# A change to a kernel

A Trainium2 kernel in Tile for eight cores. Each change is traced through the code before it is run; then its result is given, and at the end why.

## The inputs

From the reference program:

~~~python
kernel_name = 'mk_vit_tower_d1_tok_img1024_r4_f737c2'
~~~

The reference program's inputs, by name, type and shape, before any split over the cores:

~~~text
x: bfloat16 [16, 3, 256, 256]
L0_tok_scharr: bfloat16 [2, 1, 3, 3]
L0_attn_w_in: bfloat16 [1336, 256]
L0_attn_w_out: bfloat16 [256, 512]
L0_attn_dt_bias: bfloat16 [8]
L0_attn_D: bfloat16 [8]
L0_ffn_shared_w1: bfloat16 [1024, 256]
L0_ffn_shared_w2: bfloat16 [256, 1024]
L0_ffn_experts_w1: bfloat16 [8, 1024, 256]
L0_ffn_experts_w2: bfloat16 [8, 256, 1024]
L0_ffn_gate_w: bfloat16 [8, 256]
~~~

## The kernel

This version passes the check below.

~~~python
from contextlib import ExitStack
import ml_dtypes
import numpy as np
import concourse.bass as bass
import concourse.tile as tile
from concourse import mybir
F32 = mybir.dt.float32
BF = mybir.dt.bfloat16
F16 = mybir.dt.float16
I32 = mybir.dt.int32
U32 = mybir.dt.uint32
ALU = mybir.AluOpType
ACTF = mybir.ActivationFunctionType
ALL = ("core_a", "core_b", "hbm")
GRAY = (0.2989, 0.587, 0.114)
EPS = 1e-5
MAGIC = 12582912.0
TWO_PI = 6.283185307179586
def input_shard_spec():
    return {
        "x": (ALL, None, None, None),
        "L0_ffn_experts_w1": (ALL, None, None),
        "L0_ffn_experts_w2": (ALL, None, None),
        "L0_ffn_shared_w1": (ALL, None),
        "L0_ffn_shared_w2": (None, ALL),
    }
def _const_table():
    k = np.arange(128)[:, None]
    m = np.arange(128)[None, :]
    bf = ml_dtypes.bfloat16
    ident = (k == m).astype(bf)
    s0 = (k == m - 1).astype(bf)
    s2 = (k == m + 1).astype(bf)
    tri = (k <= np.arange(256)[None, :]).astype(bf)
    c = np.zeros((128, 32), np.float32)
    c[:, 0:8] = np.arange(8)[None, :]
    c[:, 8] = EPS
    c[:, 9] = -0.5
    c[:, 10] = np.pi / 2
    c[:, 11] = 1.0
    for dx in range(3):
        for ch in range(3):
            c[dx * 3 + ch, 12 + dx] = 0.5 * GRAY[ch]
    c[:, 15] = np.where((np.arange(128) % 32) >= 8, -1.0, 0.0)
    c[:, 16:24] = np.arange(128)[:, None] + 1 + 128 * np.arange(8)[None, :]
    return np.concatenate([ident, s0, s2, tri, c.view(bf)], axis=1)
def _late_table():
    bf = ml_dtypes.bfloat16
    ones = np.ones((128, 128), bf)
    hsel = np.zeros((128, 2, 128), bf)
    for kg in range(2):
        for q in range(4):
            for j in (0, 8):
                hsel[q * 32 + j + kg * 4 + q, kg, :] = 1.0
    io = np.tile(np.arange(1, 513, dtype=np.float16)[None, :], (128, 1)).view(bf)
    return np.concatenate([ones, hsel.reshape(128, 256), io], axis=1)
def kernel(tc, ins, outs):
    nc = tc.nc
    out = outs[0]
    x = ins["x"]
    v, s, g, pe = nc.vector, nc.scalar, nc.gpsimd, nc.tensor
    ctab = nc.inline_tensor(_const_table(), name="ctab")
    ltab = nc.inline_tensor(_late_table(), name="ltab")
    NCOL = 4608
    ENG = mybir.EngineType
    order = {ENG.PE, ENG.Activation, ENG.DVE}
    with (
        tc.sbuf_pool(name="w", bufs=1) as wp,
        tc.sbuf_pool(name="sb", bufs=1) as sb,
        tc.sbuf_pool(name="rot", bufs=4) as rot,
        ExitStack() as late,
    ):
        early = ExitStack()
        ep_ = early.enter_context(tc.sbuf_pool(name="early", bufs=1))
        phA = ExitStack()
        psA = phA.enter_context(tc.psum_pool(name="psA", bufs=8))
        def ps(shape, dt=F32, name="mm"):
            return psA.tile(shape, dt, tag="mm", name=name)
        cb = sb.tile([128, 704], BF, name="cb")
        nc.sync.dma_start(out=cb[:], in_=ctab[:, :])
        scb = sb.tile([128, 18], BF, name="scb")
        scharr = ins["L0_tok_scharr"]
        nc.scalar.dma_start(out=scb[:], in_=scharr[:, :, :, :].flatten().partition_broadcast(128))
        hr = ep_.tile([9, 2, 2, 256], BF, name="hr")
        v.memset(hr[:], 0.0)
        s.preload_act_table_set("natural_log_exp_and_others")
        ident = cb[:, 0:128]
        S = [cb[:, 128:256], ident, cb[:, 256:384]]
        tri = cb[:, 384:640]
        cf = cb[:, 640:704].bitcast(F32)
        xt = ep_.tile([128, 2, 2, 3, 256], BF, name="xt")
        for lc in range(2):
            nc.sync.dma_start(
                out=xt[:, lc, :, :, :].rearrange("p b c d -> p (b c) d"),
                in_=x[:, :, lc * 128:(lc + 1) * 128, :].rearrange("b c p d -> p (b c) d"))
        gr = ep_.tile([128, 2, 2, 258], BF, name="gr")
        g.memset(gr[:], 0.0)
        for dx in range(3):
            lo, hi = max(0, 1 - dx), min(256, 257 - dx)
            for i in range(2):
                eng = nc.sync if i == 0 else g
                eng.dma_start(
                    out=hr[dx * 3:dx * 3 + 3, i, :, lo:hi],
                    in_=x[:, :, 127 + i, lo + dx - 1:hi + dx - 1].rearrange("b c d -> c b d"))
        win = ins["L0_attn_w_in"]
        wn = ep_.tile([128, 11, 256], BF, name="wn")
        nc.sync.dma_start(out=wn[:, 0:10, :], in_=win[0:1280, :].rearrange("(k p) d -> p k d", p=128))
        nc.sync.dma_start(out=wn[0:56, 10, :], in_=win[1280:1336, :])
        won = ep_.tile([128, 2, 512], BF, name="won")
        nc.sync.dma_start(out=won[:], in_=ins["L0_attn_w_out"].rearrange("(k p) e -> p k e", p=128))
        e1 = ep_.tile([128, 8, 256], BF, name="e1")
        nc.sync.dma_start(out=e1[:], in_=ins["L0_ffn_experts_w1"][0].rearrange("(k p) d -> p k d", p=128))
        s1 = ep_.tile([128, 256], BF, name="s1")
        nc.sync.dma_start(out=s1[:], in_=ins["L0_ffn_shared_w1"][:, :])
        s2 = ep_.tile([128, 2, 128], BF, name="s2")
        nc.sync.dma_start(out=s2[:], in_=ins["L0_ffn_shared_w2"].rearrange("(k p) e -> p k e", p=128))
        e2 = ep_.tile([128, 2, 1024], BF, name="e2")
        nc.sync.dma_start(out=e2[:], in_=ins["L0_ffn_experts_w2"][0].rearrange("(k p) e -> p k e", p=128))
        dtb = sb.tile([128, 8], BF, name="dtb")
        g.dma_start(out=dtb[:], in_=ins["L0_attn_dt_bias"][:].partition_broadcast(128))
        dsk = sb.tile([128, 8], BF, name="dsk")
        g.dma_start(out=dsk[:], in_=ins["L0_attn_D"][:].partition_broadcast(128))
        lt = sb.tile([128, 896], BF, name="lt")
        nc.sync.dma_start(out=lt[:], in_=ltab[:, :])
        ones = lt[:, 0:128]
        hsel = lt[:, 128:384]
        io1 = lt[:, 384:896].bitcast(F16)
        gwn = sb.tile([8, 256], BF, name="gwn")
        nc.sync.dma_start(out=gwn[:], in_=ins["L0_ffn_gate_w"][:, :])
        bia = sb.tile([128, 56], F32, name="bia")
        uT = ep_.tile([128, 2, 2, 258], BF, name="uT")
        h = sb.tile([128, 2, 2, 256], F32, name="h")
        hf = h[:].rearrange("p b l d -> p (b l) d")
        u = ep_.tile([128, 4, 256], BF, name="u")
        winT = ep_.tile([128, 2, 1336], BF, name="winT")
        winD = ep_.tile([128, 2, 512], BF, name="winD")
        wrep = ep_.tile([128, 2, 2, 4, 32], BF, name="wrep")
        wou = sb.tile([128, 4, 256], BF, name="wou")
        gwT = sb.tile([128, 2, 8], BF, name="gwT")
        mine = ep_.tile([128, NCOL], BF, name="mine")
        g.memset(uT[:], 0.0)
        g.memset(bia[:], 0.0)
        def layernorm(src, dst, ts, tag, pw):
            n = len(ts)
            st = sb.tile([128, n, 6], F32, name=tag + "st")
            mv = sb.tile([128, n, 2], F32, name=tag + "mv")
            rs = sb.tile([128, n], F32, name=tag + "rs")
            for i, t in enumerate(ts):
                v.bn_stats(st[:, i, :], src[:, t, :])
            for i, t in enumerate(ts):
                v.bn_aggr(mv[:, i, :], st[:, i, :])
            if pw:
                v.tensor_scalar_add(rs[:], mv[:, :, 1], EPS)
                g.tensor_tensor(rs[:], rs[:], cf[:, 9:10].to_broadcast([128, n]), ALU.pow)
            else:
                s.activation(rs[:], mv[:, :, 1], ACTF.Ln, bias=cf[:, 8:9])
                s.activation(rs[:], rs[:], ACTF.Exp, scale=-0.5)
            for i, t in enumerate(ts):
                v.tensor_scalar(dst[:, t, :], src[:, t, :], mv[:, i, 0:1], rs[:, i:i + 1], ALU.subtract, ALU.mult)
        with tc.manual_schedule(engines=order):
            wu = ps([128, 512], name="wu")
            for _ in range(9):
                pe.matmul(wu[:], ident, cb[:, 0:512], start=True, stop=True)
            scf = sb.tile([128, 18], F32, name="scf")
            v.tensor_scalar_mul(scf[:], scb[:], 0.5)
            V = ep_.tile([128, 6, 128], BF, name="V")
            for i in range(6):
                o, dx = i // 3, i % 3
                s.activation(V[:, i, :], S[0], ACTF.Copy, scale=scf[:, o * 9 + dx:o * 9 + dx + 1])
            def taps(o):
                for dy in (1, 2):
                    for dx in range(3):
                        c = o * 9 + dy * 3 + dx
                        v.scalar_tensor_tensor(V[:, o * 3 + dx, :], S[dy], scf[:, c:c + 1], V[:, o * 3 + dx, :], ALU.mult, ALU.add)
            taps(0)
            hl = sb.tile([9, 4, 128], BF, name="hl")
            hs9 = sb.tile([9, 6, 3], F32, name="hs9")
            hs = sb.tile([9, 2, 3], F32, name="hs")
            g.memset(hl[:], 0.0)
            g.tensor_tensor(hs9[:], scb[0:9, :].rearrange("p (a x) -> p a x", x=3), cf[0:9, 12:15].unsqueeze(1).to_broadcast([9, 6, 3]), ALU.mult)
            hsf = hs[:].rearrange("p a b -> p (a b)")
            g.tensor_tensor(hsf, hs9[:, :, 0], hs9[:, :, 1], ALU.add)
            g.tensor_tensor(hsf, hsf, hs9[:, :, 2], ALU.add)
            for o in range(2):
                g.tensor_copy(hl[:, o * 2, 127:128], hs[:, o, 2:3])
                g.tensor_copy(hl[:, o * 2 + 1, 0:1], hs[:, o, 0:1])
            g.tensor_copy(bia[:, 0:8], dtb[:])
            t1s = []
            for lc in range(2):
                t1 = rot.tile([128, 2, 256], F32, tag="f5", name="t1")
                s.mul(t1[:], xt[:, lc, :, 0, :], GRAY[0])
                t1s.append(t1)
            for lc in range(2):
                t2 = rot.tile([128, 2, 256], F32, tag="f5", name="t2")
                eng = v
                eng.scalar_tensor_tensor(t2[:], xt[:, lc, :, 1, :], GRAY[1], t1s[lc][:], ALU.mult, ALU.add)
                v.scalar_tensor_tensor(gr[:, lc, :, 1:257], xt[:, lc, :, 2, :], GRAY[2], t2[:], ALU.mult, ALU.add)
                if lc == 0:
                    taps(1)
            def conv(lc):
                ep = []
                for o in range(2):
                    p = ps([128, 2, 256], name="e")
                    for dx in range(3):
                        pe.matmul(p[:], V[:, o * 3 + dx, :], gr[:, lc, :, dx:dx + 256], start=dx == 0, stop=False)
                    pe.matmul(p[:], hl[:, o * 2 + lc, :], hr[:, 1 - lc, :, :], start=False, stop=True)
                    ep.append(p)
                ab = rot.tile([128, 2, 256], F32, tag="f5", name="ab")
                s.activation(ab[:], ep[0][:], ACTF.Abs)
                ab2 = rot.tile([128, 2, 256], F32, tag="f5", name="ab2")
                s.activation(ab2[:], ep[1][:], ACTF.Abs)
                v.tensor_tensor(h[:, :, lc, :], ab[:], ab2[:], ALU.add)
            def win_T(kc, lo):
                p = ps([128, 1024], BF, name="tp")
                if lo:
                    for k in range(8):
                        pe.transpose(p[:, k * 128:(k + 1) * 128], wn[:, k, kc * 128:(kc + 1) * 128], ident)
                    if kc == 0:
                        s.copy(winT[:, kc, 0:1024], p[:])
                    else:
                        v.tensor_copy(winT[:, kc, 0:1024], p[:])
                    g.tensor_tensor(
                        winD[:, kc, :].rearrange("p (h e) -> p h e", h=8),
                        winT[:, kc, 512:1024].rearrange("p (h e) -> p h e", h=8),
                        dsk[:].unsqueeze(2).to_broadcast([128, 8, 64]), ALU.mult)
                    return
                for k in range(8, 10):
                    pe.transpose(p[:, (k - 8) * 128:(k - 7) * 128], wn[:, k, kc * 128:(kc + 1) * 128], ident)
                pe.transpose(p[:, 256:312], wn[0:56, 10, kc * 128:(kc + 1) * 128], ident[0:56, 0:56])
                if kc == 0:
                    s.copy(winT[:, kc, 1024:1296], p[:, 0:272])
                    s.mul(winT[:, kc, 1296:1304], p[:, 272:280], -1.0)
                    s.mul(winT[:, kc, 1304:1336], p[:, 280:312], -2.0)
                else:
                    v.tensor_copy(winT[:, kc, 1024:1296], p[:, 0:272])
                    v.tensor_scalar_mul(winT[:, kc, 1296:1304], p[:, 272:280], -1.0)
                    v.tensor_scalar_mul(winT[:, kc, 1304:1336], p[:, 280:312], -2.0)
                for i in range(2):
                    g.tensor_copy(wrep[:, kc, i, :, :], winT[:, kc, 1024 + i * 128:1056 + i * 128].unsqueeze(1).to_broadcast([128, 4, 32]))
            def u_T(lc):
                for kc in range(2):
                    p = ps([128, 256], BF, name="tp")
                    for b in range(2):
                        pe.transpose(p[:, b * 128:(b + 1) * 128], u[:, b * 2 + lc, kc * 128:(kc + 1) * 128], ident)
                    dst = uT[:, kc, :, 1 + lc * 128:129 + lc * 128]
                    pv = p[:].rearrange("p (b t) -> p b t", b=2)
                    if kc == 0:
                        s.copy(dst, pv)
                    else:
                        v.tensor_copy(dst, pv)
            tl = [e1[:, hc, kc * 128:(kc + 1) * 128] for kc in range(2) for hc in range(8)]
            tl += [e2[:, dc, hc * 128:(hc + 1) * 128] for hc in range(8) for dc in range(2)]
            tl += [s1[:, kc * 128:(kc + 1) * 128] for kc in range(2)]
            tl += [s2[:, dc, :] for dc in range(2)]
            def mine_T(i0, eng):
                n = min(8, 36 - i0)
                p = ps([128, 1024], BF, name="tp")
                for j in range(n):
                    pe.transpose(p[:, j * 128:(j + 1) * 128], tl[i0 + j], ident)
                if eng is s:
                    s.copy(mine[:, i0 * 128:(i0 + n) * 128], p[:, 0:n * 128])
                else:
                    v.tensor_copy(mine[:, i0 * 128:(i0 + n) * 128], p[:, 0:n * 128])
            def ln_stat(src, ts, tag):
                n = len(ts)
                st = sb.tile([128, n, 6], F32, name=tag + "st")
                mv = sb.tile([128, n, 2], F32, name=tag + "mv")
                rs = sb.tile([128, n], F32, name=tag + "rs")
                for i, t in enumerate(ts):
                    v.bn_stats(st[:, i, :], src[:, t, :])
                for i, t in enumerate(ts):
                    v.bn_aggr(mv[:, i, :], st[:, i, :])
                s.activation(rs[:], mv[:, :, 1], ACTF.Ln, bias=cf[:, 8:9])
                s.activation(rs[:], rs[:], ACTF.Exp, scale=-0.5)
                return mv, rs
            def ln_norm(src, dst, ts, mv, rs):
                for i, t in enumerate(ts):
                    v.tensor_scalar(dst[:, t, :], src[:, t, :], mv[:, i, 0:1], rs[:, i:i + 1], ALU.subtract, ALU.mult)
            conv(0)
            st0 = ln_stat(hf, (0, 2), "a0")
            conv(1)
            win_T(0, False)
            win_T(1, False)
            ln_norm(hf, u, (0, 2), *st0)
            u_T(0)
            st1 = ln_stat(hf, (1, 3), "a1")
            win_T(0, True)
            win_T(1, True)
            ln_norm(hf, u, (1, 3), *st1)
            u_T(1)
            mine_T(32, v)
            mine_T(0, s)
            psm = ps([128, 4, 56], name="psm")
            for t in range(4):
                b, lc = t // 2, t % 2
                for kc in range(2):
                    pe.matmul(psm[:, t, :], uT[:, kc, b, 1 + lc * 128:129 + lc * 128], winT[:, kc, 1280:1336], start=kc == 0, stop=kc == 1)
            vv = sb.tile([128, 4, 56], F32, name="vv")
            v.tensor_tensor(vv[:], psm[:], bia[:].unsqueeze(1).to_broadcast([128, 4, 56]), ALU.add)
            sp = sb.tile([128, 4, 56], F32, name="sp")
            v.scalar_tensor_tensor(sp[:], vv[:], -1.0, vv[:], ALU.mult, ALU.min)
            s.activation(sp[:], sp[:], ACTF.Exp)
            s.activation(sp[:], sp[:], ACTF.Ln, bias=1.0)
            def proj(lhs, m):
                p = ps([m, 2, 256], name="pj")
                for kc in range(2):
                    pe.matmul(p[:], lhs(kc), uT[:, kc, :, 1:257], start=kc == 0, stop=kc == 1)
                return p
            bcp = []
            for i in range(2):
                p = proj(lambda kc: wrep[:, kc, i, :, :].rearrange("p a b -> p (a b)"), 128)
                q = proj(lambda kc: winT[:, kc, 1056 + i * 128:1152 + i * 128], 96)
                bcp.append((p, q))
            mine_T(8, v)
            v.scalar_tensor_tensor(sp[:], vv[:], 0.0, sp[:], ALU.max, ALU.add)
            dt = sp[:, :, 0:8]
            v.scalar_tensor_tensor(sp[:, :, 8:16], sp[:, :, 8:16], 1e-4, dt, ALU.max, ALU.mult)
            ex = sb.tile([128, 4, 48], F32, name="ex")
            s.activation(ex[:], sp[:, :, 8:56], ACTF.Exp, scale=-1.0)
            abf = sb.tile([128, 4, 8], BF, name="abf")
            v.tensor_scalar_mul(abf[:], sp[:, :, 8:16], -1.0)
            al, tr, sg = ex[:, :, 0:8], ex[:, :, 8:16], ex[:, :, 16:48]
            inc_ = ep_.tile([128, 4, 8, 32], F16, name="inc_")
            th = sb.tile([128, 4, 32], F32, name="th")
            v.tensor_scalar_add(th[:], sg, -0.5)
            for hg in range(2):
                v.tensor_tensor(
                    inc_[:, :, hg * 4:hg * 4 + 4, :], th[:].unsqueeze(2).to_broadcast([128, 4, 4, 32]),
                    dt[:, :, hg * 4:hg * 4 + 4].unsqueeze(3).to_broadcast([128, 4, 4, 32]), ALU.mult)
            gam = sb.tile([128, 4, 8], F32, name="gam")
            v.tensor_tensor(gam[:], tr, dt, ALU.mult)
            bet = sb.tile([128, 4, 8], F32, name="bet")
            v.tensor_tensor(bet[:], dt, gam[:], ALU.subtract)
            v.tensor_tensor(bet[:], bet[:], al, ALU.mult)
            reps, rests = [], []
            for i, nm in enumerate("BC"):
                p, q = bcp[i]
                r = ep_.tile([128, 512], BF, name="rep" + nm)
                s.copy(r[:], p[:].rearrange("p b t -> p (b t)"))
                reps.append(r)
                rr = ep_.tile([96, 512], BF, name="rest" + nm)
                s.copy(rr[:], q[:].rearrange("p b t -> p (b t)"))
                rests.append(rr)
            brep, crep = reps
            brest, crest = rests
            s.preload_act_table_set("silu_and_others")
            pc = ps([128, 4, 8], name="pc")
            for t in range(4):
                lc = t % 2
                pe.matmul(pc[:, t, :], tri[:, 0:128], abf[:, t, :], start=True, stop=lc == 0)
                if lc == 1:
                    pe.matmul(pc[:, t, :], ones, abf[:, t - 1, :], start=False, stop=True)
            ncum = sb.tile([128, 4, 8], F32, name="ncum")
            abr = ep_.tile([128, 4, 128], BF, name="abr")
            g.memset(abr[:], 0.0)
            for t in range(4):
                for j in range(2):
                    g.tensor_copy(
                        abr[:, t, :].rearrange("p (q j) -> p q j", q=4)[:, :, j * 8:j * 8 + 8],
                        abf[:, t, :].unsqueeze(1).to_broadcast([128, 4, 8]))
            crow = ep_.tile([128, 512], BF, name="crow")
            def decay_rows():
                p = ps([128, 2, 256], name="cro")
                for b in range(2):
                    pe.matmul(p[:, b, :], abr[:, b * 2, :], tri, start=True, stop=True)
                    pe.matmul(p[:, b, 128:256], abr[:, b * 2 + 1, :], tri[:, 0:128], start=False, stop=False, skip_group_check=True)
                pf = p[:].rearrange("p b t -> p (b t)")
                chi = ep_.tile([128, 512], BF, name="chi")
                s.copy(chi[:], pf)
                return lambda: v.scalar_tensor_tensor(crow[:], chi[:], cf[:, 15:16], pf, ALU.mult, ALU.add)
            KT = ep_.tile([128, 2, 2, 512], BF, name="KT")
            QT = ep_.tile([128, 2, 2, 512], BF, name="QT")
            sz = ep_.tile([128, 4, 512], BF, name="sz")
            xb = ep_.tile([128, 4, 512], BF, name="xb")
            def theta_mm(gi):
                pt = ps([128, 2, 256], name="th")
                for b in range(2):
                    for lc in range(2):
                        lhs = inc_[:, b * 2 + lc, 4 * gi:4 * gi + 4, :].rearrange("p h r -> p (h r)")
                        pe.matmul(pt[:, b, lc * 128:256], lhs, tri[:, 0:256 - lc * 128], start=lc == 0, stop=lc == 0, skip_group_check=lc != 0)
                return pt[:].rearrange("p b t -> p (b t)")
            def zproj(k):
                p = proj(lambda kc: winT[:, kc, k * 128:(k + 1) * 128], 128)
                return lambda: s.activation(sz[:, k, :], p[:].rearrange("p b t -> p (b t)"), ACTF.Silu)
            def xproj(t, pool, tag, nb):
                b, lc = t // 2, t % 2
                px = pool.tile([128, 512], F32, tag=tag, name="px", bufs=nb)
                pxs = pool.tile([128, 512], F32, tag=tag, name="pxs", bufs=nb)
                for sh, p in ((1, px), (0, pxs)):
                    for kc in range(2):
                        pe.matmul(p[:], uT[:, kc, b, sh + lc * 128:sh + lc * 128 + 128], winT[:, kc, 512:1024], start=kc == 0, stop=kc == 1)
                def ev():
                    xa = rot.tile([128, 8, 64], BF, tag="xa", name="xa")
                    v.tensor_tensor(xa[:], px[:].rearrange("p (h e) -> p h e", h=8), gam[:, t, :].unsqueeze(2).to_broadcast([128, 8, 64]), ALU.mult)
                    xc = rot.tile([128, 8, 64], BF, tag="xa", name="xc")
                    v.tensor_tensor(xc[:], pxs[:].rearrange("p (h e) -> p h e", h=8), bet[:, t, :].unsqueeze(2).to_broadcast([128, 8, 64]), ALU.mult)
                    g.tensor_tensor(xb[:, t, :], xa[:].rearrange("p h e -> p (h e)"), xc[:].rearrange("p h e -> p (h e)"), ALU.add)
                return ev
            def rope_act(ptf):
                rr = rot.tile([128, 512], F32, tag="f5", name="rr")
                s.activation(rr[:], ptf, ACTF.Identity, bias=MAGIC)
                v.scalar_tensor_tensor(rr[:], rr[:], MAGIC, ptf, ALU.subtract, ALU.subtract)
                cs = rot.tile([128, 2, 512], BF, tag="cs", name="cs", bufs=2)
                ra = rot.tile([128, 512], F32, tag="f5", name="ra")
                return rr, ra, cs
            def rope_sin(gi, rr, ra, cs):
                s.activation(cs[:, 1, :], rr[:], ACTF.Sin, scale=-TWO_PI)
                s.activation(ra[:], rr[:], ACTF.Abs)
                s.activation(cs[:, 0, :], ra[:], ACTF.Sin, scale=-TWO_PI, bias=cf[:, 10:11])
                for i in (1, 0):
                    v.tensor_tensor(KT[:, gi, i, :], cs[:, i, :], brep[:], ALU.mult)
                    v.tensor_tensor(QT[:, gi, i, :], cs[:, i, :], crep[:], ALU.mult)
            r0 = rope_act(theta_mm(0))
            v.tensor_scalar_mul(ncum[:], pc[:], -1.0)
            x0 = xproj(0, psA, "mm", 8)
            x0()
            r1 = rope_act(theta_mm(1))
            dr = decay_rows()
            rope_sin(0, *r0)
            dr()
            z0 = zproj(0)
            z0()
            x1 = xproj(1, psA, "mm", 8)
            x1()
            z1 = zproj(1)
            rope_sin(1, *r1)
            z1()
            mine_T(16, v)
            x2 = xproj(2, psA, "mm", 8)
            x2()
            z2 = zproj(2)
            z2()
            z3 = zproj(3)
            z3()
            s.preload_act_table_set("natural_log_exp_and_others")
            mine_T(24, s)
            x3 = xproj(3, psA, "mm", 8)
            x3()
            p = ps([128, 1024], BF, name="tp")
            for k in range(4):
                for dc in range(2):
                    pe.transpose(p[:, k * 256 + dc * 128:k * 256 + (dc + 1) * 128], won[:, dc, k * 128:(k + 1) * 128], ident)
            v.tensor_copy(wou[:].rearrange("p k e -> p (k e)"), p[:])
            p = ps([128, 16], BF, name="tp")
            for kc in range(2):
                pe.transpose(p[:, kc * 8:(kc + 1) * 8], gwn[:, kc * 128:(kc + 1) * 128], ident[0:8, 0:8])
            v.tensor_copy(gwT[:].rearrange("p k e -> p (k e)"), p[:])
        pieces = ((4096, 4608), (0, 2048), (2048, 4096))
        parts = [wp.tile([128, 8, b_ - a_], BF, name="every%d" % a_) for a_, b_ in pieces]
        with tc.collective(replica_groups=[list(range(8))], shared_outs=[q[:] for q in parts], sems=3) as cc:
            for (a_, b_), q, sem in zip(pieces, parts, cc.sems):
                cc.remote_dma_broadcast_einops(q[:], mine[:, a_:b_], remote_sem=sem, repeat="R p f -> S p R f")
            for q, sem in zip(parts, cc.sems):
                cc.wait_inc(sem, 16, acquire=[q[:]])
        wsh, w1a, w2a = parts
        phA.close()
        phB = ExitStack()
        psB = phB.enter_context(tc.psum_pool(name="psB", bufs=1))
        def ps(shape, dt=F32, name="mm"):
            return psB.tile(shape, dt, tag="mm", name=name, bufs=1)
        gT = sb.tile([128, 4, 512], BF, name="gT")
        h2 = sb.tile([128, 4, 256], F32, name="h2")
        u2 = sb.tile([128, 4, 256], BF, name="u2")
        u2T = sb.tile([128, 2, 512], BF, name="u2T")
        lg = sb.tile([128, 4, 8], F32, name="lg")
        m8 = sb.tile([128, 4, 8], F32, name="m8")
        ix = sb.tile([128, 4, 8], U32, name="ix")
        ixf = sb.tile([128, 4, 2], F32, name="ixf")
        df = sb.tile([128, 4, 1], F32, name="df")
        gg = sb.tile([128, 4, 2], F32, name="gg")
        gb = sb.tile([128, 2, 4], BF, name="gb")
        oh = sb.tile([128, 2, 4, 8], F32, name="oh")
        sel = sb.tile([128, 4, 8], BF, name="sel")
        seq = [(b, pr) for b in range(2) for pr in range(4)]
        Es, Ms, pys = {}, {}, {}
        def stA(i):
            b, pr = seq[i]
            crs = [psB.tile([128, 256], F32, tag="cr", name="pcr", bufs=2) for _ in range(2)]
            for hh in range(2):
                hd = pr * 2 + hh
                ko, kg = (hd % 4) * 32, hd // 4
                pe.matmul(crs[hh][:], hsel[ko:ko + 32, kg * 128:kg * 128 + 128], crow[ko:ko + 32, b * 256:b * 256 + 256], start=True, stop=True)
            for hh in range(2):
                hd = pr * 2 + hh
                E = rot.tile([128, 384], BF, tag="E", name="E", bufs=4)
                s.activation(E[:, 0:256], crs[hh][:], ACTF.Exp, bias=ncum[:, b * 2, hd:hd + 1])
                s.activation(E[:, 256:384], crs[hh][:, 128:256], ACTF.Exp, bias=ncum[:, b * 2 + 1, hd:hd + 1])
                Es[i, hh] = E
        def stB(i):
            b, pr = seq[i]
            bt = b * 256
            reg = ((0, 256, bt, bt), (256, 384, bt + 128, bt + 128))
            pgs = []
            for hh in range(2):
                pg = psB.tile([128, 512], F32, tag="pg", name="pg", bufs=3)
                pgs.append(pg)
                for r, (p0, p1, s0, q0) in enumerate(reg):
                    pe.matmul(pg[:, p0:p1], brest[:, s0:s0 + 128], crest[:, q0:q0 + p1 - p0], start=r == 0, stop=r == 1, skip_group_check=True)
            for r, (p0, p1, s0, q0) in enumerate(reg):
                w = p1 - p0
                for i2 in range(2):
                    for hh in range(2):
                        hd = pr * 2 + hh
                        ko, kg = (hd % 4) * 32, hd // 4
                        pe.matmul(pgs[hh][:, p0:p1], KT[ko:ko + 32, kg, i2, s0:s0 + 128], QT[ko:ko + 32, kg, i2, q0:q0 + w], start=False, stop=False, skip_group_check=True)
            for hh in range(2):
                M = rot.tile([128, 384], BF, tag="M", name="M", bufs=4)
                v.scalar_tensor_tensor(M[:], Es.pop((i, hh))[:], 1.0, pgs[hh][:, 0:384], ALU.min, ALU.mult)
                md = M[:].rearrange("p (a t) -> p a t", a=3)[:, 0:3:2, :]
                g.affine_select(md, md, pattern=[[0, 2], [1, 128]], compare_op=ALU.is_ge, fill=0.0, base=0, channel_multiplier=-1)
                Ms[i, hh] = M
        def stC(i):
            b, pr = seq[i]
            gp = pr // 2
            if pr % 2 == 0:
                py = psB.tile([128, 2, 256], F32, tag="py", name="py", bufs=2)
                pys[b, gp] = py
                for gi in range(2):
                    for kc in range(2):
                        pe.matmul(py[:, gi, :], winD[:, kc, (gp * 2 + gi) * 128:(gp * 2 + gi + 1) * 128], uT[:, kc, b, 1:257], start=kc == 0 and gi == 0, stop=kc == 1, skip_group_check=gi == 1)
            py = pys[b, gp]
            gi = pr % 2
            for (c0, m0, sc) in ((128, 256, 1), (0, 0, 0)):
                for hh in range(2):
                    hd, ro = pr * 2 + hh, hh * 64
                    pe.matmul(py[ro:ro + 64, gi, c0:256], xb[:, b * 2 + sc, hd * 64:hd * 64 + 64], Ms[i, hh][:, m0:m0 + 256 - c0], start=False, stop=False, skip_group_check=True)
            if pr % 2 == 1:
                v.tensor_tensor(gT[:, gp * 2:gp * 2 + 2, b * 256:b * 256 + 256], py[:], sz[:, gp * 2:gp * 2 + 2, b * 256:b * 256 + 256], ALU.mult)
        def outp(b):
            po = ps([128, 2, 256], name="po")
            for lc in range(2):
                for k in range(4):
                    pe.matmul(po[:, lc, :], gT[:, k, b * 256 + lc * 128:b * 256 + lc * 128 + 128], wou[:, k, :], start=k == 0, stop=k == 3)
            v.tensor_tensor(h2[:, b * 2:b * 2 + 2, :], hf[:, b * 2:b * 2 + 2, :], po[:], ALU.add)
            layernorm(h2, u2, (b * 2, b * 2 + 1), "b%d" % b, b == 1)
        def u2tr(b):
            p = ps([128, 2, 2, 128], BF, name="tp")
            for kc in range(2):
                for lc in range(2):
                    pe.transpose(p[:, kc, lc, :], u2[:, b * 2 + lc, kc * 128:(kc + 1) * 128], ident)
            for kc in range(2):
                dst = u2T[:, kc, b * 256:b * 256 + 256]
                if kc == 0:
                    s.copy(dst, p[:, kc, :, :].rearrange("p l t -> p (l t)"))
                else:
                    v.tensor_copy(dst, p[:, kc, :, :].rearrange("p l t -> p (l t)"))
        def gate(b):
            tb = slice(b * 2, b * 2 + 2)
            pl = ps([128, 2, 8], name="pl")
            for lc in range(2):
                t = b * 2 + lc
                for kc in range(2):
                    pe.matmul(pl[:, lc, :], u2T[:, kc, t * 128:(t + 1) * 128], gwT[:, kc, :], start=kc == 0, stop=kc == 1)
            v.tensor_copy(lg[:, tb, :], pl[:])
            for t in (b * 2, b * 2 + 1):
                v.max(m8[:, t, :], lg[:, t, :])
            for t in (b * 2, b * 2 + 1):
                v.max_index(ix[:, t, :], m8[:, t, :], lg[:, t, :])
            v.tensor_copy(ixf[:, tb, :], ix[:, tb, 0:2])
            io8 = cf[:, 0:8].unsqueeze(1).to_broadcast([128, 2, 8])
            for k in range(2):
                v.tensor_tensor(oh[:, k, tb, :], io8, ixf[:, tb, k:k + 1].to_broadcast([128, 2, 8]), ALU.is_equal)
            v.tensor_tensor(sel[:, tb, :], oh[:, 0, tb, :], oh[:, 1, tb, :], ALU.add)
            v.tensor_tensor(df[:, tb, :], m8[:, tb, 0:1], m8[:, tb, 1:2], ALU.subtract)
        def gate2():
            s.activation(df[:], df[:], ACTF.Tanh, scale=0.5)
            v.tensor_scalar(gg[:, :, 0:1], df[:], 0.5, 0.5, ALU.mult, ALU.add)
            v.tensor_scalar(gg[:, :, 1:2], df[:], -0.5, 0.5, ALU.mult, ALU.add)
            v.tensor_copy(gb[:], gg[:].rearrange("p t k -> p k t"))
        def shared1(b, hc2, pool, **kw):
            p = pool.tile([128, 2, 256], F32, name="ph", **kw)
            for i in range(2):
                hc = hc2 * 2 + i
                for kc in range(2):
                    pe.matmul(p[:, i, :], wsh[:, hc, kc * 128:(kc + 1) * 128], u2T[:, kc, b * 256:b * 256 + 256], start=kc == 0, stop=kc == 1)
            s.activation(Hs[:, b, hc2 * 2:hc2 * 2 + 2, :], p[:], ACTF.Silu)
        def shared2(b, lcs, po):
            for lc in lcs:
                for hc in range(8):
                    pe.matmul(po[:, lc, :], Hs[:, b, hc, lc * 128:(lc + 1) * 128], wsh[:, hc, 256:512], start=hc == 0, stop=hc == 7)
        Hs = wp.tile([128, 2, 8, 256], BF, name="Hs")
        with tc.manual_schedule(engines=order):
            extra = {4: [lambda: outp(0)], 6: [lambda: u2tr(0)], 7: [lambda: gate(0)]}
            for i in range(-2, 8):
                if i + 2 < 8:
                    stA(i + 2)
                if 0 <= i + 1 < 8:
                    stB(i + 1)
                if i >= 0:
                    stC(i)
                    for f in extra.get(i, ()):
                        f()
            s.preload_act_table_set("silu_and_others")
            outp(1)
            for i in range(4):
                shared1(0, i, psB, tag="pg", bufs=3)
            u2tr(1)
            po0 = psB.tile([128, 2, 256], F32, tag="py", name="po0", bufs=2)
            shared2(0, (0,), po0)
            gate(1)
            shared2(0, (1,), po0)
            pp = ps([128, 5, 8], name="pp")
            for t in range(4):
                pe.matmul(pp[:, 4, :], ones, sel[:, t, :], start=t == 0, stop=t == 3)
            for t in range(4):
                for t2 in range(t + 1):
                    pe.matmul(pp[:, t, :], tri[:, 0:128] if t2 == t else ones, sel[:, t2, :], start=t2 == 0, stop=t2 == t)
            cnt = sb.tile([128, 8], F32, name="cnt")
            v.tensor_copy(cnt[:], pp[:, 4, :])
            cum = sb.tile([128, 8], F32, name="cum")
            v.tensor_tensor_scan(cum[:], cf[:, 11:12].to_broadcast([128, 8]), cnt[:], 0.0, ALU.mult, ALU.add)
            v.tensor_tensor(cum[:], cum[:], cnt[:], ALU.subtract)
            ci = sb.tile([1, 16], I32, name="ci")
            v.tensor_scalar_max(ci[:, 0:8], cnt[0:1, :], 1.0)
            v.tensor_copy(ci[:, 8:16], cum[0:1, :])
            sl = sb.tile([128, 4, 8], F32, name="sl")
            v.tensor_tensor(sl[:], pp[:, 0:4, :], sel[:], ALU.mult)
            gate2()
            v.tensor_tensor(h2[:, 0:2, :], h2[:, 0:2, :], po0[:], ALU.add)
            gs4 = sb.tile([128, 2, 4, 8], F32, name="gs4")
            gsl = sb.tile([128, 4, 8], F32, name="gsl")
            v.tensor_tensor(gsl[:], sl[:], cum[:].unsqueeze(1).to_broadcast([128, 4, 8]), ALU.add)
            for k in range(2):
                v.tensor_tensor(gs4[:, k, :, :], gsl[:], oh[:, k, :, :], ALU.mult)
            gs = sb.tile([128, 2, 4], F32, name="gs")
            v.reduce_sum(gs[:], gs4[:], axis=mybir.AxisListType.X)
            gsh = sb.tile([128, 2, 4], BF, name="gsh")
            v.tensor_copy(gsh[:], gs[:])
            gso = sb.tile([128, 2, 4], BF, name="gso")
            v.tensor_tensor(gso[:], gs[:], gsh[:], ALU.subtract)
        phB.close()
        early.close()
        lp = late.enter_context(tc.sbuf_pool(name="late", bufs=2))
        psC = late.enter_context(tc.psum_pool(name="psC", bufs=1))
        usel = lp.tile([128, 2, 2, 512], BF, name="usel", bufs=1)
        ystat = lp.tile([128, 2, 2, 512], BF, name="ystat", bufs=1)
        g.memset(ystat[:], 0.0)
        yc = lp.tile([128, 2, 1536], BF, name="yc", bufs=1)
        ysl = lp.tile([128, 8, 256], BF, name="ysl", bufs=1)
        RT = lp.tile([128, 2, 512], F16, name="RT", bufs=1)
        GT = lp.tile([128, 2, 512], BF, name="GT", bufs=1)
        PT = lp.tile([128, 8, 512], BF, name="PT", bufs=1)
        fin = lp.tile([128, 4, 256], BF, name="fin", bufs=1)
        why = "ci is clamped to 1..512 and its offsets to 0..1024 by construction"
        def regs(eng, lo, hi, plain, pair):
            vals = [nc.values_load(ci[0:1, e:e + 1], engines=(eng.engine,), min_val=1, max_val=512, skip_runtime_bounds_check_because=why) for e in range(lo, hi)]
            if plain:
                rr = [eng.shape_register(e) for e in range(lo, hi)]
                eng.move_shape(rr, [[(1, q)] for q in vals])
                for e in range(lo, hi):
                    nreg[plain, e] = rr[e - lo]
            if pair:
                rr = [eng.shape_register(8 + e) for e in range(lo, hi)]
                eng.move_shape(rr, [[(1, q), (512, 2)] for q in vals])
                for e in range(lo, hi):
                    nreg[pair, e] = rr[e - lo]
        nreg = {}
        with tc.manual_schedule(engines=order):
            regs(v, 0, 4, "v", None)
            for i in range(4):
                shared1(1, i, psC, tag="hp", bufs=2)
            def sel_P(e):
                vr = nreg["v", e]
                P = lp.tile([128, 4, 512], BF, name="P")
                for t in range(4):
                    v.tensor_scalar(P[:, t, :].shape_from_register(vr), io1.shape_from_register(vr), sl[:, t, e:e + 1], None, ALU.is_equal)
                return P
            def gather(e, P):
                pr, sr2 = nreg["pe", e], nreg["s2", e]
                us = psC.tile([128, 2, 512], F32, tag="us", name="us", bufs=1)
                for dc in range(2):
                    for t in range(4):
                        pe.matmul(us[:, dc, :].shape_from_register(pr), u2[:, t, dc * 128:(dc + 1) * 128], P[:, t, :].shape_from_register(pr), start=t == 0, stop=t == 3)
                s.activation(usel[:, e % 2, :, :].shape_from_register(sr2), us[:].shape_from_register(sr2), ACTF.Copy)
            def mid(e, hp, H):
                pr, sr2 = nreg["pe", e], nreg["s2", e]
                p = psC.tile([128, 2, 512], F32, tag="hp", name="hp", bufs=2)
                for hi in range(2):
                    hc = hp * 2 + hi
                    for kc in range(2):
                        pe.matmul(p[:, hi, :].shape_from_register(pr), w1a[:, e, kc * 1024 + hc * 128:kc * 1024 + (hc + 1) * 128],
                                  usel[:, e % 2, kc, :].shape_from_register(pr), start=kc == 0, stop=kc == 1)
                s.activation(H[:, hp * 2:hp * 2 + 2, :].shape_from_register(sr2), p[:].shape_from_register(sr2), ACTF.Silu)
            def back(e, H, py, dc):
                pr = nreg["pe", e]
                for hc in range(8):
                    pe.matmul(py[:, dc, :].shape_from_register(pr), w2a[:, e, hc * 256 + dc * 128:hc * 256 + (dc + 1) * 128],
                              H[:, hc, :].shape_from_register(pr), start=hc == 0, stop=hc == 7)
            def put(e, py):
                sr2 = nreg["s2", e]
                s.activation(ystat[:, e % 2, :, :].shape_from_register(sr2), py[:].shape_from_register(sr2), ACTF.Copy)
            def compact(e):
                off = nc.values_load(ci[0:1, 8 + e:9 + e], engines=(v.engine,), min_val=0, max_val=1024, skip_runtime_bounds_check_because=why)
                v.tensor_copy(yc[:, :, bass.ds(off, 512)], ystat[:, e % 2, :, :])
            def ptk(k):
                A = lp.tile([128, 2, 512], BF, name="A")
                v.tensor_scalar(A[:], RT[:], cf[:, 16 + k:17 + k], None, ALU.is_equal)
                v.tensor_tensor(A[:], A[:], GT[:], ALU.mult)
                g.tensor_tensor(PT[:, k, :], A[:, 0, :], A[:, 1, :], ALU.add)
            def newH():
                return lp.tile([128, 8, 512], BF, name="H")
            def newY():
                return psC.tile([128, 2, 512], F32, tag="yp", name="yp", bufs=1)
            P0 = sel_P(0)
            regs(pe, 0, 4, "pe", None)
            regs(pe, 4, 8, "pe", None)
            regs(s, 0, 4, None, "s2")
            gather(0, P0)
            po1 = newY()[:].rearrange("p a b -> p (a b)")[:, 0:512].rearrange("p (a b) -> p a b", a=2)
            shared2(1, (0, 1), po1)
            v.tensor_tensor(h2[:, 2:4, :], h2[:, 2:4, :], po1, ALU.add)
            regs(v, 4, 8, "v", None)
            H = {0: newH()}
            mid(0, 0, H[0])
            mid(0, 1, H[0])
            rt = newY()
            for k in range(2):
                for t in range(4):
                    pe.matmul(rt[:, k, t * 128:(t + 1) * 128], gsh[:, k, t:t + 1].to_broadcast([128, 128]), ident, start=True, stop=False)
                    pe.matmul(rt[:, k, t * 128:(t + 1) * 128], gso[:, k, t:t + 1].to_broadcast([128, 128]), ident, start=False, stop=True)
            P1 = sel_P(1)
            v.tensor_copy(RT[:], rt[:])
            mid(0, 2, H[0])
            mid(0, 3, H[0])
            gather(1, P1)
            regs(s, 4, 8, None, "s2")
            rg = newY()
            for k in range(2):
                for t in range(4):
                    pe.matmul(rg[:, k, t * 128:(t + 1) * 128], gb[:, k, t:t + 1].to_broadcast([128, 128]), ident, start=True, stop=True)
            v.tensor_copy(GT[:], rg[:])
            for e in range(1, 8):
                H[e] = newH()
                P2 = sel_P(e + 1) if e < 7 else None
                if e > 1:
                    compact(e - 2)
                ptk(e - 1)
                py = newY()
                mid(e, 0, H[e])
                mid(e, 1, H[e])
                back(e - 1, H[e - 1], py, 0)
                mid(e, 2, H[e])
                mid(e, 3, H[e])
                back(e - 1, H[e - 1], py, 1)
                put(e - 1, py)
                if P2 is not None:
                    gather(e + 1, P2)
            py = newY()
            back(7, H[7], py, 0)
            back(7, H[7], py, 1)
            compact(6)
            put(7, py)
            ptk(7)
            compact(7)
            for k4 in range(4):
                p = psC.tile([128, 512], BF, tag="hp", name="tp", bufs=2)
                for k in range(2):
                    for dc in range(2):
                        sl0 = (k4 * 2 + k) * 128
                        pe.transpose(p[:, k * 256 + dc * 128:k * 256 + (dc + 1) * 128], yc[:, dc, sl0:sl0 + 128], ident)
                dst = ysl[:, k4 * 2:k4 * 2 + 2, :].rearrange("p k d -> p (k d)")
                if k4 % 2 == 0:
                    s.copy(dst, p[:])
                else:
                    v.tensor_copy(dst, p[:])
            for tp in range(2):
                acc = psC.tile([128, 2, 256], F32, tag=("us", "yp")[tp], name="acc", bufs=1)
                for ti in range(2):
                    t = tp * 2 + ti
                    for k in range(8):
                        pe.matmul(acc[:, ti, :], PT[:, k, t * 128:(t + 1) * 128], ysl[:, k, :], start=k == 0, stop=k == 7)
                v.tensor_tensor(fin[:, tp * 2:tp * 2 + 2, :], h2[:, tp * 2:tp * 2 + 2, :], acc[:], ALU.add)
        allo = lp.tile([128, 8, 1024], BF, name="allo", bufs=1)
        with tc.collective(replica_groups=[list(range(8))], shared_outs=[allo[:]], sems=1) as cc:
            (recv,) = cc.sems
            inc = cc.remote_dma_broadcast_einops(allo[:], fin[:].rearrange("p t d -> p (t d)"), remote_sem=recv, repeat="R p f -> S p R f")
            cc.wait_inc(recv, inc, acquire=[allo[:]])
        for r in range(8):
            eng = nc.sync if r % 2 == 0 else nc.scalar
            eng.dma_start(
                out=out[2 * r:2 * r + 2, :, :].rearrange("b (l p) d -> p b l d", p=128),
                in_=allo[:, r, :].rearrange("p (b l d) -> p b l d", b=2, l=2),
            )
~~~

## The check

Each version is built for the chip and then run in the instruction-level simulator with its race detector on. The run must end, and the outputs must be finite and agree with the reference within bounds. A version can fail by a data race, a semaphore race, a deadlock, NaN or inf, wrong values, a read of memory that it has not written, or a refusal by the build. The simulator fills memory that was never written with NaN and refuses most reads of bytes that still belong to an earlier tile. Tile gives a tile its slot at its first write; tiles of one tag take their slots in the order in which the code first writes them, while other ready work may be reordered; a deadlock over slots is found when the kernel is built. The race detector takes semaphore waits and drains, with what follows from them, as order. Queue order serves between TensorE's matmuls and transposes, except in the row-tile case below; on another engine it does not order a compute instruction's write after an earlier compute instruction's read, whatever the distance. It also counts as data races, when nothing orders them, two engines on one PSUM bank and 32-partition quadrant, reads included; two matmuls from different row tiles of one tiling mode into one bank and quadrant; and two Pool instructions in which different Q7 cores both read or both write the same 16 partitions, the cores being counted from each operand's start partition. A wait on an engine's compute instruction covers its earlier compute instructions. Most reads of SBUF or PSUM bytes last written under another tensor's name are refused, padding included.

## Change 1, to the kernel above

~~~diff
--- before.py
+++ after.py
@@ -4,6 +4,7 @@
 import concourse.bass as bass
 import concourse.tile as tile
 from concourse import mybir
+from concourse.replica_groups import PhysicalAddress, get_dma_mask_from_physical, logical_to_physical_core_id
 F32 = mybir.dt.float32
 BF = mybir.dt.bfloat16
 F16 = mybir.dt.float16
@@ -770,14 +771,28 @@
                     for k in range(8):
                         pe.matmul(acc[:, ti, :], PT[:, k, t * 128:(t + 1) * 128], ysl[:, k, :], start=k == 0, stop=k == 7)
                 v.tensor_tensor(fin[:, tp * 2:tp * 2 + 2, :], h2[:, tp * 2:tp * 2 + 2, :], acc[:], ALU.add)
-        allo = lp.tile([128, 8, 1024], BF, name="allo", bufs=1)
-        with tc.collective(replica_groups=[list(range(8))], shared_outs=[allo[:]], sems=1) as cc:
-            (recv,) = cc.sems
-            inc = cc.remote_dma_broadcast_einops(allo[:], fin[:].rearrange("p t d -> p (t d)"), remote_sem=recv, repeat="R p f -> S p R f")
-            cc.wait_inc(recv, inc, acquire=[allo[:]])
-        for r in range(8):
-            eng = nc.sync if r % 2 == 0 else nc.scalar
-            eng.dma_start(
-                out=out[2 * r:2 * r + 2, :, :].rearrange("b (l p) d -> p b l d", p=128),
-                in_=allo[:, r, :].rearrange("p (b l d) -> p b l d", b=2, l=2),
-            )
+        allo = lp.tile([128, 2, 8, 512], BF, name="allo", bufs=1)
+        with tc.collective(replica_groups=[list(range(8))], shared_outs=[allo[:]], sems=2) as cc:
+            for arm in tc.SwitchCoreId([ENG.Pool], n=128):
+                r = arm.logical % 8
+                phys = [logical_to_physical_core_id(arm.logical - r + q) for q in range(8)]
+                root = PhysicalAddress.from_phys(phys[0])
+                if r:
+                    for p in range(2):
+                        cc.remote_dma(
+                            allo[:, p, r, :], fin[:, p * 2:p * 2 + 2, :].rearrange("p t d -> p (t d)"), remote_sem=cc.sems[p],
+                            pid=root.pnc, routing_id=root.rid, dma_engine_mask=get_dma_mask_from_physical(phys[r], phys[0]))
+                else:
+                    cc.wait_entry_barrier(synchronizes=[allo[:]])
+                    for p in range(2):
+                        n = sum(get_dma_mask_from_physical(phys[q], phys[0]).bit_count() for q in range(1, 8))
+                        cc.wait_inc(cc.sems[p], n, acquire=[allo[:, p, :, :]])
+        for p in range(2):
+            nc.sync.dma_start(
+                out=out[p, :, :].rearrange("(l p) d -> p l d", p=128),
+                in_=fin[:, p * 2:p * 2 + 2, :])
+            for r in range(1, 8):
+                eng = nc.sync if r % 2 == 0 else nc.scalar
+                eng.dma_start(
+                    out=out[2 * r + p, :, :].rearrange("(l p) d -> p l d", p=128),
+                    in_=allo[:, p, r, :].rearrange("p (l d) -> p l d", l=2))
~~~

### Trace

1. The hunks, in order.
   - Import: adds `PhysicalAddress`, `get_dma_mask_from_physical`, `logical_to_physical_core_id`.
   - `allo`: [128, 8, 1024] becomes [128, 2, 8, 512] BF, same pool `lp`, `bufs=1`.
   - Collective: `sems=1` becomes `sems=2`. The broadcast becomes a `SwitchCoreId` over Pool, with two point-to-point `remote_dma` on r = 1..7, and a barrier plus two waits on r = 0.
   - Output: 8 DMAs from `allo` become, for each p in 0, 1, one DMA from `fin` and seven from `allo[:, p, r, :]`, on the SP and ACT queues.

2. Space. Old `allo` takes 8·1024·2 = 16384 bytes per partition and new `allo` takes 2·8·512·2 = 16384 bytes. There is no growth, so no total is needed.

3. Shapes of the transfer. `fin` is [128, 4, 256]. The slice `fin[:, p*2:p*2+2, :]` is [128, 2, 256], and `"p t d -> p (t d)"` gives [128, 512]. `allo[:, p, r, :]` is [128, 512]. They agree for p = 0 and p = 1. Tile index t is b·2 + lc, so p is the batch index b and the two inner tiles are the two row halves.

4. Shapes of the output. `out[2*r + p]` is [256, 256], and `"(l p) d -> p l d", p=128` gives [128, 2, 256]. The inner `p=128` is a rearrange keyword and does not disturb the loop variable. `allo[:, p, r, :].rearrange("p (l d) -> p l d", l=2)` gives [128, 2, 256].
   - First trip: p = 0 writes `out[0]` from `fin[:, 0:2, :]`.
   - Middle: p = 0, r = 4 writes `out[8]`.
   - Last: p = 1, r = 7 writes `out[15]`.
   - All 16 indices are covered once per core. For core 0 this is the former `out[2*r:2*r+2]` ordering.

5. Do the semaphore counts fit on the root? Each sender posts on `cc.sems[p]` at the root with a mask made from `(phys[r], phys[0])`. The wait sums `bit_count()` of the same masks for q = 1..7. The earlier broadcast waits use 16 for eight senders, which fits two engines per sender. If each mask has two bits, n = 14 here. The sum is formed from the same expression as the senders use, provided each engine in a mask posts one increment. `sems[0]` gets only p = 0 and `sems[1]` only p = 1, so no other increment can meet either wait.

6. Can a sender write the root's `allo` too early? The root calls `cc.wait_entry_barrier(synchronizes=[allo[:]])` while the senders do not call it. How a sender's `remote_dma` takes the other side of that barrier is in the builder and not printed. No fault is claimed from it.

7. Operands: the remote DMA is SBUF to SBUF in BF on both sides, without a cast. The output DMAs issued from `nc.sync` and `nc.scalar` also move BF without a cast, assuming `out` kept its dtype; the old lines moved the same BF data to it. None of them is a transpose, so the erratum on transposes beside remote writes is not in play.

8. Is `fin` complete before it is read? `fin` is written by two `v.tensor_tensor` lines, for tp = 0 and tp = 1. Slices 0:2 and 2:4 are read by Pool's DMA and by SP's DMA. Both are tracked reads after DVE writes, and several readers do not conflict.

9. Who writes `allo` on each core? Old lines: `remote_dma_broadcast_einops(allo[:], ...)` ran on every core, so each core received eight pieces, and `wait_inc(recv, inc, acquire=[allo[:]])` ran on every core. New lines: the only destination is `pid=root.pnc, routing_id=root.rid`, where `root = PhysicalAddress.from_phys(phys[0])`.
   - On core r = 0 slots 1..7 of both halves arrive. Slot 0 is never written, but no line reads it, since the loop is `range(1, 8)` and `out[p]` comes from `fin`.
   - On core r = 1 the two sends go out to core 0. Nothing lands in core 1's own `allo`.
   - The same holds for r = 4 and r = 7.

10. Who reads `allo` on those cores? The output loops stand after the `with tc.collective` block, at the indentation of `kernel`, outside the `SwitchCoreId` arms. They carry no test on the core. So core 1 also runs `in_=allo[:, p, r, :]` for r = 1..7. At p = 0, r = 1 the ACT queue reads 1024 bytes per partition of core 1's `allo`, and no one has written these under that name. The wait with `acquire` was removed for this core too, as it now sits only in the `else` arm.

11. What do those bytes hold? `lp` was opened after `early.close()`, so its range can fall on former early tiles such as `winT`, `mine` or `KT`, or on bytes never touched. In the first case the bytes were last written under another name and the read is refused. In the second they are unwritten fill. Could `shared_outs=[allo[:]]` count as a write? It declares the buffer to the dependency tracker, but on core 1 no printed line moves data into it.

12. Would the values on these cores matter as well? On core 1, `out[0:2]` would get core 1's own `fin`, which belongs at `out[2:4]`, and `out[2:16]` the stale bytes. Whether the comparison looks beyond core 0 is not printed. The refusal of the read comes before any comparison.

13. Weighing. Core 0's path holds together: shapes, counts and indices fit. The output reads of `allo` on seven of eight cores have no writer, on every schedule, and no branch excludes them. This is met when the first such output DMA runs on a core with r ≥ 1. Wrong or NaN outputs on these cores come later. The remaining way to pass is a check that neither follows reads of `allo` there nor compares those cores' outputs. The forecast is a read of memory not written, or still holding an earlier tile's data.

Verdict before the run: it reads memory that it has not written, or goes out of bounds (chance of passing: 20 in 100).

### Result

The version read memory that it had not written, or went out of bounds.

~~~text
concourse.bass_interp.WorkerFailure: Worker process crashed during simulation: 2 (exit code 1), 3 (exit code 1), 4 (exit code 1), 5 (exit code 1), 6 (exit code 1)
Worker 2 raised RuntimeError: Attempt to read data for sbuf tensor allo_1837 (id: 180) accessed memory that's potentially conflicting with
- KT_420 (line 372, id: 65)
- QT_421 (line 373, id: 66)
(The other workers' errors are in this exception's `raised`, and on stderr.)
~~~

## Trying a fix

Steps 9 to 11 found it: worker 2's read of `allo_1837`, refused over `KT_420` and `QT_421`, is step 10's unguarded output read on a core nobody sends to. A repair must confine the whole output block to the root's arms, which keeps the gather one-way.

~~~diff
--- before.py
+++ after.py
@@ -788,11 +788,13 @@
                         n = sum(get_dma_mask_from_physical(phys[q], phys[0]).bit_count() for q in range(1, 8))
                         cc.wait_inc(cc.sems[p], n, acquire=[allo[:, p, :, :]])
-        for p in range(2):
-            nc.sync.dma_start(
-                out=out[p, :, :].rearrange("(l p) d -> p l d", p=128),
-                in_=fin[:, p * 2:p * 2 + 2, :])
-            for r in range(1, 8):
-                eng = nc.sync if r % 2 == 0 else nc.scalar
-                eng.dma_start(
-                    out=out[2 * r + p, :, :].rearrange("(l p) d -> p l d", p=128),
-                    in_=allo[:, p, r, :].rearrange("p (l d) -> p l d", l=2))
+        for arm in tc.SwitchCoreId([nc.sync.engine, nc.scalar.engine], n=128):
+            if arm.logical % 8 == 0:
+                for p in range(2):
+                    nc.sync.dma_start(
+                        out=out[p, :, :].rearrange("(l p) d -> p l d", p=128),
+                        in_=fin[:, p * 2:p * 2 + 2, :])
+                    for r in range(1, 8):
+                        eng = nc.sync if r % 2 == 0 else nc.scalar
+                        eng.dma_start(
+                            out=out[2 * r + p, :, :].rearrange("(l p) d -> p l d", p=128),
+                            in_=allo[:, p, r, :].rearrange("p (l d) -> p l d", l=2))
~~~

Cores with r of 1 to 7 no longer read `allo`, and the root's reads follow the join, so they wait for the announced counts. No space or count changes. Two risks remain: the second switch on two engines may be refused by the build, and the seven other cores leave `out` unwritten, which fails if the check compares every core. That second risk is the heavier one. Chance of passing: 55 in 100.

The patched version passed the check.

The pass confirms that the refused reads are gone once the output block runs in the root's arms only; the patched version was not run on a chip. The build took the second switch. The patch cures the fault and keeps the one-way gather. The word "must" before the run was too strict: only the reads of `allo` had to be confined to the root, or those bytes written under that name on the other cores too, since the write of `out[p]` from `fin` reads bytes that every core has written. It gives up any write of `out` on the seven other cores; the pass suggests, without proof, that the comparison does not hold those outputs to the reference.

## Why change 1 failed

The check refuses most reads of bytes last written under another tensor's name; that rule comes from the check. In the passing kernel the broadcast filled each core's `allo` and `acquire=[allo[:]]` ordered the reads behind it. On a chip the failing version would give stale bytes in the other cores' `out` without an error (not run); the root's result does not depend on them.

The trace in hindsight. Steps 9 to 11 decided it, and apart from one sentence of step 10, taken up below, they hold: nothing writes a non-root core's `allo`, and the output reads carry no core test.

The runs settle that worker 2's bytes belonged to earlier tiles, the refused case of step 11, and that `shared_outs` did not count as a write. Step 12's doubt is likely settled too: the patched version passes with `out` unwritten on the seven other cores. Step 5's two-bit mask was a guess, and step 6's barrier rested on lines not printed; the pass raised no fault at either in the simulator.

One sentence of step 10 is false in effect: it says that the wait was removed for core 1 too. The call does sit only in the root's arm, but a read after the join waits on every core for the largest count over the arms, and the join pads the other arms up to it. So the wait remains on the other cores; it brings no bytes into their `allo`. The forecast does not rest on that sentence.

To carry over. When a broadcast becomes a gather to one core, check that every read of the receive buffer is limited to that core, or that those bytes are written under that name on the other cores too.
